# A change to a kernel

A Trainium2 kernel in Tile for eight cores. Each change is traced through the code before it is run; then its result is given, and at the end why.

## The reference

~~~python
import numpy as np
import jax
import jax.numpy as jnp
def _softmax(x, axis=-1):
    return jax.nn.softmax(x, axis=axis)
def _gelu(x):
    return jax.nn.gelu(x, approximate=True)
def _silu(x):
    return jax.nn.silu(x)
def _sigmoid(x):
    return jax.nn.sigmoid(x)
def _layernorm(x, axis=-1, eps=1e-05):
    m = jnp.mean(x, axis=axis, keepdims=True)
    v = jnp.var(x, axis=axis, keepdims=True)
    return (x - m) / jnp.sqrt(v + eps)
def _scatter_add(tgt, idx, src, axis=0):
    return tgt.at[idx].add(src)
def _segment_sum(src, seg, n):
    return jax.ops.segment_sum(src, seg, n)
kernel_name = 'mk_seq_postln_d1_jaxref_r8_26aad3'
def setup_float32(seed: int=0):
    np.random.seed(seed)
    _w = jnp.asarray
    def _L0_attn_setup():
        import jax, jax.numpy as jnp
        import numpy as np
        import math
        NUM_HEADS = 8
        D_HEAD = 128
        DEPTH = 1
        LAMBDA_INIT = 0.8 - 0.6 * math.exp(-0.3 * DEPTH)
        EPS = 1e-05
        key = jax.random.key(0)
        ks = jax.random.split(key, 10)
        B, N, D = (2, 256, 128)
        s = 0.02
        return {'X': jax.random.normal(ks[0], (B, N, D), jnp.float32), 'Wq': jax.random.normal(ks[1], (2 * D_HEAD * NUM_HEADS, D), jnp.float32) * s, 'Wk': jax.random.normal(ks[2], (2 * D_HEAD * NUM_HEADS, D), jnp.float32) * s, 'Wv': jax.random.normal(ks[3], (2 * D_HEAD * NUM_HEADS, D), jnp.float32) * s, 'Wo': jax.random.normal(ks[4], (D, 2 * D_HEAD * NUM_HEADS), jnp.float32) * s, 'lambda_q1': jax.random.normal(ks[5], (NUM_HEADS, D_HEAD), jnp.float32) * 0.1, 'lambda_k1': jax.random.normal(ks[6], (NUM_HEADS, D_HEAD), jnp.float32) * 0.1, 'lambda_q2': jax.random.normal(ks[7], (NUM_HEADS, D_HEAD), jnp.float32) * 0.1, 'lambda_k2': jax.random.normal(ks[8], (NUM_HEADS, D_HEAD), jnp.float32) * 0.1, 'rms_scale': jnp.ones((2 * D_HEAD,), jnp.float32)}
    _L0_attn_in = _L0_attn_setup()
    def _L0_ffn_setup():
        import jax, jax.numpy as jnp
        import numpy as np
        NUM_EXPERTS = 8
        EXPERT_CAPACITY = 2.0
        key = jax.random.key(0)
        k1, k2, k3, k4 = jax.random.split(key, 4)
        B, T, C, H, E = (4, 512, 128, 512, NUM_EXPERTS)
        x = jax.random.normal(k1, (B, T, C), jnp.float32)
        gate_w = jax.random.normal(k2, (C, E), jnp.float32) * 0.02
        w1 = jax.random.normal(k3, (E, C, H), jnp.float32) * 0.02
        w2 = jax.random.normal(k4, (E, H, C), jnp.float32) * 0.02
        return {'x': x, 'gate_w': gate_w, 'w1': w1, 'w2': w2}
    _L0_ffn_in = _L0_ffn_setup()
    _d = {'L0_attn_X': _L0_attn_in['X'], 'L0_attn_Wq': _L0_attn_in['Wq'], 'L0_attn_Wk': _L0_attn_in['Wk'], 'L0_attn_Wv': _L0_attn_in['Wv'], 'L0_attn_Wo': _L0_attn_in['Wo'], 'L0_attn_lambda_q1': _L0_attn_in['lambda_q1'], 'L0_attn_lambda_k1': _L0_attn_in['lambda_k1'], 'L0_attn_lambda_q2': _L0_attn_in['lambda_q2'], 'L0_attn_lambda_k2': _L0_attn_in['lambda_k2'], 'L0_attn_rms_scale': _L0_attn_in['rms_scale'], 'L0_ffn_gate_w': _L0_ffn_in['gate_w'], 'L0_ffn_w1': _L0_ffn_in['w1'], 'L0_ffn_w2': _L0_ffn_in['w2']}
    _x0 = _d['L0_attn_X']
    _d['L0_attn_X'] = jax.random.normal(jax.random.fold_in(jax.random.key(0), 1), (2, 1024, 128), dtype=_x0.dtype)
    del _x0
    return _d
def reference_float32(L0_attn_X, L0_attn_Wq, L0_attn_Wk, L0_attn_Wv, L0_attn_Wo, L0_attn_lambda_q1, L0_attn_lambda_k1, L0_attn_lambda_q2, L0_attn_lambda_k2, L0_attn_rms_scale, L0_ffn_gate_w, L0_ffn_w1, L0_ffn_w2):
    def _L0_attn_ref(X, Wq, Wk, Wv, Wo, lambda_q1, lambda_k1, lambda_q2, lambda_k2, rms_scale):
        import jax, jax.numpy as jnp
        import numpy as np
        import math
        NUM_HEADS = 8
        D_HEAD = 128
        DEPTH = 1
        LAMBDA_INIT = 0.8 - 0.6 * math.exp(-0.3 * DEPTH)
        EPS = 1e-05
        B, N, D = X.shape
        H, dh = (NUM_HEADS, D_HEAD)
        def proj(W):
            y = jnp.einsum('bnd,ed->bne', X, W)
            return y.reshape(B, N, H, 2 * dh).transpose(0, 2, 1, 3)
        Q = proj(Wq)
        K = proj(Wk)
        V = proj(Wv)
        Q1, Q2 = (Q[..., :dh], Q[..., dh:])
        K1, K2 = (K[..., :dh], K[..., dh:])
        lam1 = jnp.exp(jnp.sum(lambda_q1 * lambda_k1, axis=-1))
        lam2 = jnp.exp(jnp.sum(lambda_q2 * lambda_k2, axis=-1))
        lam = (lam1 - lam2 + LAMBDA_INIT)[None, :, None, None]
        scaling = 1.0 / math.sqrt(dh)
        A1 = jnp.einsum('bhqd,bhkd->bhqk', Q1, K1) * scaling
        A2 = jnp.einsum('bhqd,bhkd->bhqk', Q2, K2) * scaling
        attn = jax.nn.softmax(A1, axis=-1) - lam * jax.nn.softmax(A2, axis=-1)
        O = jnp.einsum('bhqk,bhkd->bhqd', attn, V)
        rms = jnp.sqrt(jnp.mean(O * O, axis=-1, keepdims=True) + EPS)
        O = O / rms * rms_scale
        O = O * (1.0 - LAMBDA_INIT)
        O = O.transpose(0, 2, 1, 3).reshape(B, N, H * 2 * dh)
        return jnp.einsum('bne,de->bnd', O, Wo)
    def _L0_ffn_ref(x, gate_w, w1, w2):
        import jax, jax.numpy as jnp
        import numpy as np
        NUM_EXPERTS = 8
        EXPERT_CAPACITY = 2.0
        B, T, C = x.shape
        E = gate_w.shape[1]
        cap = int(EXPERT_CAPACITY * T / E)
        scores = jnp.einsum('BTC,CE->BTE', x, gate_w)
        probs = jax.nn.softmax(scores, axis=-1)
        probs_et = jnp.transpose(probs, (0, 2, 1))
        top_p, top_idx = jax.lax.top_k(probs_et, cap)
        xin = jnp.take_along_axis(x[:, None, :, :], top_idx[..., None], axis=2)
        h = jax.nn.gelu(jnp.einsum('BElC,ECH->BElH', xin, w1), approximate=False)
        y = jnp.einsum('BElH,EHC->BElC', h, w2)
        y = y * top_p[..., None]
        b_idx = jnp.arange(B)[:, None, None]
        out = jnp.zeros((B, T, C), x.dtype).at[b_idx, top_idx].add(y)
        return out
    x = L0_attn_X
    x = _layernorm(x + _L0_attn_ref(x, L0_attn_Wq, L0_attn_Wk, L0_attn_Wv, L0_attn_Wo, L0_attn_lambda_q1, L0_attn_lambda_k1, L0_attn_lambda_q2, L0_attn_lambda_k2, L0_attn_rms_scale), axis=-1)
    x = _layernorm(x + _L0_ffn_ref(x, L0_ffn_gate_w, L0_ffn_w1, L0_ffn_w2), axis=-1)
    return x
_drawn_inputs = setup_float32
def setup_float32(seed=0):
    import zlib
    import numpy as np
    out = dict(_drawn_inputs(seed))
    spreads = {'L0_attn_rms_scale': (1.0, 0.2)}
    factors = {'L0_attn_lambda_k2': 3.025, 'L0_ffn_gate_w': 5.373, 'L0_ffn_w1': 4.805, 'L0_ffn_w2': 4.739}
    for name, (base, spread) in spreads.items():
        noise = np.random.default_rng([zlib.crc32(name.encode()), seed]).standard_normal(out[name].shape)
        drawn = base * np.exp(spread * noise) if base else spread * noise
        out[name] = jnp.asarray(drawn.astype(out[name].dtype))
    for name, factor in factors.items():
        out[name] = (out[name] * factor).astype(out[name].dtype)
    return out
def setup_inputs():
    return {k: jnp.asarray(v).astype(jnp.bfloat16) for k, v in setup_float32(0).items()}
def reference(**inputs):
    out = reference_float32(**{k: v.astype(jnp.float32) for k, v in inputs.items()})
    return jax.tree.map(lambda v: v.astype(jnp.bfloat16), out)
~~~

## The kernel

This version passes the check below. Parts that the changes do not touch are left out, as marked.

~~~python
import math
import concourse.bass as bass
from concourse import mybir
from concourse.libnrt import PhysicalAddress, get_dma_mask_from_physical, logical_to_physical_core_id
from concourse.masks import make_identity
F32 = mybir.dt.float32
F16 = mybir.dt.float16
BF = mybir.dt.bfloat16
ALU = mybir.AluOpType
ACTF = mybir.ActivationFunctionType
ENG = mybir.EngineType
LAMBDA_INIT = 0.8 - 0.6 * math.exp(-0.3)
SCALE = 1.0 / math.sqrt(128.0)
EPS = 1e-5
GROUP = [list(range(8))]
ROUNDS = 4
CAND = 32
S_MIN = 1.0
S_MAX = 32768.0
WAYS = CAND + 1
def input_shard_spec():
    return {"L0_attn_X": ("core_a", None, None)}
def kernel(tc, ins, outs):
    nc = tc.nc
    with tc.manual_schedule(engines={ENG.PE, ENG.Activation, ENG.DVE, ENG.Pool, ENG.SP}):
        kernel_body(tc, nc, ins, outs)
def kernel_body(tc, nc, ins, outs):
    X = ins["L0_attn_X"]
    out = outs[0]
    with tc.sbuf_pool(name="cst", bufs=1) as cst, tc.sbuf_pool(name="work", bufs=3) as work:
        wqo = cst.tile([128, 2, 128], BF, name="wqo")
        wko = cst.tile([128, 2, 128], BF, name="wko")
        wvo = cst.tile([128, 2, 128], BF, name="wvo")
        woo = cst.tile([128, 128, 2], BF, name="woo")
        wq0 = cst.tile([128, 2, 128], BF, name="wq0")
        wk0 = cst.tile([128, 2, 128], BF, name="wk0")
        xk = cst.tile([128, 8, 128], BF, name="xk")
        w1 = cst.tile([128, 8, 512], BF, name="w1")
        w2 = cst.tile([128, 8, 4, 128], BF, name="w2")
        gw = cst.tile([128, 8], BF, name="gw")
        gs = cst.tile([128, 2], BF, name="gs")
        lam4 = cst.tile([8, 4, 128], BF, name="lam4")
        Wq, Wk, Wv, Wo = (ins["L0_attn_W" + c] for c in "qkvo")
        pairs = "(p j) d -> p j d"
        warm = cst.tile([128, 256], BF, name="warm")
        idb = cst.tile([128, 128], BF, name="idb")
# ... lines 47 to 50 left out
        make_identity(nc, idb[:])
        nc.scalar.preload_act_table_set("natural_log_exp_and_others")
        pid_sp = nc.sync.partition_id()
        pid_act = nc.scalar.partition_id()
        hrow = bass.ds(pid_sp * 256, 256)
        hrow_act = bass.ds(pid_act * 256, 256)
        nc.sync.dma_start(out=wqo[:], in_=Wq[hrow, :].rearrange(pairs, j=2))
        nc.sync.dma_start(out=wko[:], in_=Wk[hrow, :].rearrange(pairs, j=2))
        nc.scalar.dma_start(out=woo[:], in_=Wo[:, hrow_act].rearrange("d (p j) -> d p j", j=2))
        nc.scalar.dma_start(out=wvo[:], in_=Wv[hrow_act, :].rearrange(pairs, j=2))
        nc.gpsimd.dma_start(out=gw[:], in_=ins["L0_ffn_gate_w"][:, :])
        nc.gpsimd.dma_start(out=gs[:], in_=ins["L0_attn_rms_scale"].rearrange("(p j) -> p j", j=2))
        for i, n in enumerate(("lambda_q1", "lambda_k1", "lambda_q2", "lambda_k2")):
            nc.sync.dma_start(out=lam4[:, i], in_=ins["L0_attn_" + n][:, :])
        idf = cst.tile([128, 128], F32, name="idf")
        idh = cst.tile([128, 136], F16, name="idh")
        onesf = cst.tile([128, 128], F32, name="onesf")
        onesb = cst.tile([128, 128], BF, name="onesb")
        onesh = cst.tile([128, 128], F16, name="onesh")
        mhalf = cst.tile([128, 2], F32, name="mhalf")
        epst = cst.tile([128, 1], F32, name="epst")
        xk1 = cst.tile([128, 8, 130], BF, name="xk1")
        nc.vector.memset(onesb[:], 1.0)
        nc.vector.memset(onesf[:], 1.0)
        nc.vector.memset(onesh[:], 1.0)
        nc.vector.memset(mhalf[:], -0.5)
        nc.vector.memset(epst[:], EPS)
        nc.vector.memset(xk1[:, :, 128:130], 1.0)
        ci = cst.tile([128, CAND], mybir.dt.int32, name="ci")
        cio = cst.tile([128, ROUNDS, CAND], F32, name="cio")
        nc.vector.tensor_copy(idf[:], idb[:])
        nc.vector.tensor_copy(idh[:, 0:128], idb[:])
        nc.gpsimd.tensor_copy(xk1[:, 0:4, 0:128], xk[:, 0:4])
        nc.gpsimd.tensor_copy(xk1[:, 4:8, 0:128], xk[:, 4:8])
        nc.gpsimd.iota(ci[:], [[1, CAND]], base=1, channel_multiplier=0)
        for r in range(ROUNDS):
            nc.gpsimd.tensor_scalar(cio[:, r], ci[:], float(WAYS) ** -(r + 1), None, op0=ALU.mult)
        allo = cst.tile([128, 8, 256], BF, name="allo")
        nc.gpsimd.memset(allo[:], 0.0)
        xoT = cst.tile([128, 256], BF, name="xoT")
        xT = cst.tile([128, 8, 128], BF, name="xT")
        M0 = cst.tile([128, 256], F16, name="M0")
        ownM = cst.tile([128, 256], F16, name="ownM")
        ownG = cst.tile([128, 264], F16, name="ownG")
        allM = cst.tile([128, 8, 256], F16, name="allM")
        allG = cst.tile([128, 8, 264], F16, name="allG")
        QT = cst.tile([128, 8, 512], F16, name="QT")
        nlam = cst.tile([128, 8], F32, name="nlam")
        acc = cst.tile([128, 2, 136], F32, name="acc")
        gsf = cst.tile([128, 2], F32, name="gsf")
        gwc = cst.tile([128, 8], F32, name="gwc")
        gwl = cst.tile([128, 8], F16, name="gwl")
        woT = cst.tile([128, 2, 136], F16, name="woT")
        rall = cst.tile([128, 8, 2, 2], F32, name="rall")
        okc = cst.tile([128, 1], F32, name="okc")
        flag = cst.tile([1, 1], mybir.dt.int32, name="flag")
        pid = nc.vector.partition_id()
        own_t = bass.ds((pid % 4) * 2, 2)
        x1 = cst.tile([128, 2, 128], F32, name="x1")
        x1b = cst.tile([128, 2, 128], BF, name="x1b")
        x1T = cst.tile([128, 256], BF, name="x1T")
        p = cst.tile([128, 2, 8], F32, name="p")
        pall = cst.tile([128, 8, 16], F32, name="pall")
        pown = cst.tile([128, 8, 2], F32, name="pown")
        tall = cst.tile([128, 8, 2], F32, name="tall")
        wm = cst.tile([128, 2, 8], F32, name="wm")
        z = cst.tile([128, 2, 128], F32, name="z")
        fin = cst.tile([128, 2, 128], BF, name="fin")
        def gate_and_x1(mv, rstd, t, heat):
            mxn = work.tile([128, 2], F32, name="mxn")
            d = work.tile([128, 2, 8], F32, name="d")
            se = work.tile([128, 2], F32, name="se")
            pe = work.tile([128, 2, 8], F32, name="pe")
            rse = work.tile([128, 2], F32, name="rse")
            nc.vector.tensor_reduce(mxn[:], acc[:, :, 128:136], axis=mybir.AxisListType.X, op=ALU.max)
            nc.vector.tensor_tensor(
                d[:], acc[:, :, 128:136], mxn[:].unsqueeze(2).to_broadcast([128, 2, 8]), op=ALU.subtract
            )
            nc.vector.tensor_tensor(d[:], d[:], rstd[:].unsqueeze(2).to_broadcast([128, 2, 8]), op=ALU.mult)
            nc.scalar.activation(pe[:], d[:], ACTF.Exp)
            for j in range(2):
                nc.vector.tensor_scalar(
                    x1b[:, j], acc[:, j, 0:128], mv[:, j, 0:1], rstd[:, j : j + 1], op0=ALU.subtract, op1=ALU.mult
                )
            nc.vector.tensor_reduce(se[:], pe[:], axis=mybir.AxisListType.X, op=ALU.add)
            nc.vector.reciprocal(rse[:], se[:])
            nc.vector.tensor_tensor(p[:], pe[:], rse[:].unsqueeze(2).to_broadcast([128, 2, 8]), op=ALU.mult)
            for j in range(2):
                nc.tensor.transpose(t[:, j * 128 : j * 128 + 128], x1b[:, j], idb[:])
            nc.vector.tensor_copy(x1T[:], t[:])
            for j in range(2):
                nc.gpsimd.tensor_scalar(
                    x1[:, j], acc[:, j, 0:128], mv[:, j, 0:1], rstd[:, j : j + 1], op0=ALU.subtract, op1=ALU.mult
                )
        def norm(rs, lam, us, js, P):
# ... lines 146 to 148 left out
            for j in js:
                t1[j] = work.tile([128, 128], F32, tag="t1%d" % j, name="t1")
                nc.vector.tensor_scalar(
                    t1[j][:], us[j][:, 1, 0:128], rs[:, j, 1:2], lam, op0=ALU.mult, op1=ALU.mult
                )
            for j in js:
                nc.vector.scalar_tensor_tensor(
                    out=P[:, j], in0=us[j][:, 0, 0:128], scalar=rs[:, j, 0:1], in1=t1[j][:],
                    op0=ALU.mult, op1=ALU.add,
                )
        def safe_attention():
            with tc.sbuf_pool(name="fb", bufs=1) as fb, tc.psum_pool(name="fp", bufs=1) as fp:
                xTf = fb.tile([128, 8, 128], F32, name="xTf")
                xoTf = fb.tile([128, 256], F32, name="xoTf")
# ... lines 163 to 165 left out
                t = fp.tile([128, 2, 8], F32, tag="a", name="fg")
# ... lines 167 to 171 left out
                with tc.For_i(0, 8, 1) as h:
                    rows = bass.ds(h * 256, 256)
                    wq = fb.tile([128, 2, 128], BF, tag="wq", name="wq")
                    wk = fb.tile([128, 2, 128], BF, tag="wk", name="wk")
                    nc.sync.dma_start(out=wq[:], in_=Wq[rows, :].rearrange("(m p) d -> p m d", m=2))
                    nc.sync.dma_start(out=wk[:], in_=Wk[rows, :].rearrange("(m p) d -> p m d", m=2))
                    us = fb.tile([128, 2, 2, 129], F32, tag="us", name="us")
                    for m in range(2):
                        Mf = fb.tile([128, 128], F32, tag="Mf", name="Mf")
                        Qf = fb.tile([128, 256], F32, tag="Qf", name="Qf")
                        t = fp.tile([128, 128], F32, tag="a", name="fm")
                        nc.tensor.matmul(t[:], lhsT=wq[:, m], rhs=wk[:, m], start=True, stop=True)
                        nc.vector.tensor_copy(Mf[:], t[:])
                        t = fp.tile([128, 256], F32, tag="b", name="fq")
                        nc.tensor.matmul(t[:], lhsT=Mf[:], rhs=xoTf[:], start=True, stop=True)
                        nc.vector.tensor_copy(Qf[:], t[:])
                        for j in range(2):
                            s = fp.tile([128, 2, 512], F32, tag="s", name="fs")
# ... lines 190 to 194 left out
                            mx = fb.tile([128, 1], F32, tag="mx", name="mx")
                            e = fb.tile([128, 8, 128], F16, tag="e", name="fe")
                            eT = fb.tile([128, 8, 128], F16, tag="eT", name="feT")
                            sv = s[:].rearrange("p k n -> p (k n)")
                            nc.vector.tensor_reduce(mx[:], sv, axis=mybir.AxisListType.X, op=ALU.max)
                            nc.vector.tensor_scalar(mx[:], mx[:], -SCALE, None, op0=ALU.mult)
                            nc.scalar.activation(
                                e[:].rearrange("p t q -> p (t q)"), sv, ACTF.Exp, scale=SCALE, bias=mx[:]
                            )
                            t = fp.tile([128, 8, 128], F16, tag="b", name="fet")
# ... lines 205 to 207 left out
                            u = fp.tile([128, 129], F32, tag="a", name="fu")
# ... lines 209 to 213 left out
                    P = fb.tile([128, 2, 128], F16, tag="P", name="fP")
                    PT = fb.tile([128, 2, 128], F16, tag="PT", name="fPT")
                    ss = fb.tile([128, 2], F32, tag="ss", name="fss")
                    junk = fb.tile([128, 128], F32, tag="junk", name="fjunk")
                    rs = fb.tile([128, 2, 2], F32, tag="rs", name="frs")
                    lam = fb.tile([128, 1], F32, tag="lam", name="flam")
                    nc.vector.tensor_copy(lam[:], nlam[:, bass.ds(h, 1)])
                    norm(rs, lam[:], [us[:, j] for j in range(2)], (0, 1), P)
                    t = fp.tile([128, 2, 128], F16, tag="a", name="ftp")
# ... lines 223 to 225 left out
                    for j in range(2):
                        gn = fp.tile([128, 264], F32, tag="b", name="fgn")
                        nc.tensor.matmul(
                            gn[:], lhsT=PT[:, j], rhs=allG[:, bass.ds(h, 1)].rearrange("p o f -> p (o f)"),
                            start=True, stop=True,
                        )
                        nc.vector.tensor_tensor_reduce(
                            out=junk[:], in0=gn[:, 0:128], in1=P[:, j], scale=1.0 / 256, scalar=EPS,
                            op0=ALU.mult, op1=ALU.add, accum_out=ss[:, j : j + 1],
                        )
                        nc.scalar.activation(ss[:, j : j + 1], ss[:, j : j + 1], ACTF.Ln)
                        nc.scalar.activation(ss[:, j : j + 1], ss[:, j : j + 1], ACTF.Exp, scale=-0.5)
                        nc.vector.scalar_tensor_tensor(
                            out=acc[:, j], in0=gn[:, 128:264], scalar=ss[:, j : j + 1], in1=acc[:, j],
                            op0=ALU.mult, op1=ALU.add,
                        )
                st = fb.tile([128, 2, 6], F32, name="fst")
                mv = fb.tile([128, 2, 2], F32, name="fmv")
                rstd = fb.tile([128, 2], F32, name="frstd")
# ... lines 245 to 249 left out
                gate_and_x1(mv, rstd, fp.tile([128, 256], BF, tag="a", name="fx1"), None)
        with tc.psum_pool(name="pS", bufs=3) as pS, tc.psum_pool(name="pU", bufs=3) as pU, tc.psum_pool(
            name="pM", bufs=1
        ) as pM:
            def misc(shape, dt, tag="mA", name="misc"):
                return pM.tile(shape, dt, tag=tag, name=name)
            def heat(n):
                t = pU.tile([128, 256], F32, tag="U", name="heat")
                for _ in range(n):
                    nc.tensor.matmul(t[:], lhsT=warm[:, 0:128], rhs=warm[:], start=True, stop=True)
            def maps(dst, wq, wk):
                ts = [misc([128, 128], F32, tag=tag, name="pmap") for tag in ("mA", "mB")]
                for j in range(2):
                    for m in range(2):
                        nc.tensor.matmul(
                            ts[m][:], lhsT=wq[m * 64 : m * 64 + 64, j], rhs=wk[m * 64 : m * 64 + 64, j],
                            start=(j == 0), stop=(j == 1),
                        )
                nc.scalar.copy(dst[:, 0:128], ts[0][:])
                nc.vector.tensor_copy(dst[:, 128:256], ts[1][:])
            def own_maps():
                maps(ownM, wqo, wko)
            def own_gate():
                nc.vector.tensor_copy(gsf[:], gs[:])
                t = misc([128, 8], F32, tag="mB", name="pgm")
                nc.tensor.matmul(t[:], lhsT=onesb[:], rhs=gw[:], start=True, stop=True)
                nc.vector.scalar_tensor_tensor(
                    out=gwc[:], in0=t[:], scalar=-1.0 / 128, in1=gw[:], op0=ALU.mult, op1=ALU.add
                )
                nc.vector.tensor_copy(idh[:, 128:136], gwc[:])
            def own_wo():
                t = misc([128, 2, 136], F32, tag="mA", name="pwo")
                for j in range(2):
                    nc.tensor.matmul(t[:, j], lhsT=woo[:, :, j], rhs=idh[:], start=True, stop=True)
                for j in range(2):
                    nc.vector.tensor_scalar(
                        woT[:, j], t[:, j], gsf[:, j : j + 1], 1.0 - LAMBDA_INIT, op0=ALU.mult, op1=ALU.mult
                    )
            def own_gn():
                t = misc([128, 264], F32, tag="mB", name="pgn")
                for j in range(2):
                    nc.tensor.matmul(t[:, 0:128], lhsT=wvo[:, j], rhs=wvo[:, j], start=(j == 0), stop=(j == 1))
                for j in range(2):
                    nc.tensor.matmul(t[:, 128:264], lhsT=wvo[:, j], rhs=woT[:, j], start=(j == 0), stop=(j == 1))
                nc.vector.tensor_copy(ownG[:], t[:])
            pid_pe = nc.tensor.partition_id()
            heat(5)
            maps(M0, wq0, wk0)
            heat(2)
            own_gate()
            tq = pS.tile([128, 2, 128], BF, tag="S", name="pxo")
            for j in range(2):
                nc.tensor.transpose(
                    tq[:, j], xk[:, bass.ds((pid_pe % 4) * 2 + j, 1), :].rearrange("p o d -> p (o d)"), idb[:]
                )
            nc.vector.tensor_copy(xoT[:], tq[:].rearrange("p j q -> p (j q)"))
            def emit_q(h, src):
                if h == 0:
                    for m, eng in ((0, nc.scalar.copy), (1, nc.vector.tensor_copy)):
                        t = misc([128, 256], F32, tag="mA" if m == 0 else "mB", name="pq0")
                        nc.tensor.matmul(
# ... lines 311 to 314 left out
                t = pS.tile([128, 512], F32, tag="S", name="pq")
# ... lines 316 to 321 left out
            tk = [pS.tile([128, 4, 128], BF, tag="S", name="pxk") for _ in range(2)]
# ... lines 323 to 331 left out
            ls = cst.tile([8, 2], F32, name="ls")
            le = cst.tile([8, 2], F32, name="le")
            def lam_a():
                pr = work.tile([8, 128], F32, name="pr")
                for i in range(2):
                    nc.vector.tensor_tensor_reduce(
                        out=pr[:], in0=lam4[:, 2 * i], in1=lam4[:, 2 * i + 1], scale=1.0, scalar=0.0,
                        op0=ALU.mult, op1=ALU.add, accum_out=ls[:, i : i + 1],
                    )
                nc.scalar.activation(le[:], ls[:], ACTF.Exp)
                nc.vector.tensor_tensor(gwl[:], gwc[:], idh[:, 128:136], op=ALU.subtract)
            def lam_b():
                nl8 = cst.tile([8, 1], F32, name="nl8")
# ... lines 345 to 347 left out
                dl = cst.tile([8, 8], F32, name="dl")
                nc.vector.tensor_scalar(dl[:], idf[0:8, 0:8], nl8[:], None, op0=ALU.mult)
                t = misc([128, 3, 8], F32, name="plam")
                nc.tensor.matmul(t[:, 0], lhsT=onesf[0:8, :], rhs=dl[:], start=True, stop=True)
# ... lines 352 to 359 left out
            U = {}
            E = {}
            PP = {}
            def qk(i):
                h, kt = divmod(i, 8)
                s = pS.tile([128, 512], F32, tag="S", name="S")
                if h < 7:
                    nc.tensor.matmul(s[:], lhsT=xT[:, kt], rhs=QT[:, h], start=True, stop=True)
                else:
                    j, u = divmod(kt, 4)
                    qv = QT[:, h].rearrange("p (m j q) -> p m j q", m=2, j=2)[:, :, j]
# ... lines 371 to 375 left out
                e = work.tile([128, 4, 128], F16, tag="E", bufs=8, name="E")
                nc.scalar.activation(e[:].rearrange("p a q -> p (a q)"), s[:], ACTF.Exp, scale=SCALE)
                E[i] = e
            def pv(i):
                h, kt = divmod(i, 8)
                if kt == 0:
                    U[h] = [pU.tile([128, 2, 129], F32, tag="U", name="U") for _ in range(2)]
                e = E.pop(i)
                if h < 7:
                    todo = [(j, m, kt, m * 2 + j) for j in range(2) for m in range(2)]
                else:
                    j, u = divmod(kt, 4)
                    todo = [(j, m, 2 * u + k, k * 2 + m) for k in range(2) for m in range(2)]
# ... lines 389 to 393 left out
            def us_copy(h):
                us = work.tile([128, 2, 2, 129], F32, tag="us", name="us")
                for j in range(2):
                    nc.vector.tensor_copy(us[:, j], U[h][j][:])
                PP[h] = [us]
            def post_norm(h):
                P = work.tile([128, 2, 128], F16, tag="P", name="P")
                norm(rall[:, h], nlam[:, h : h + 1], [PP[h][0][:, j] if h < 6 else U[h][j][:] for j in range(2)], (0, 1), P)
                PP[h] = [P]
            def post_t(h):
                P = PP[h][0]
                tp = misc([128, 2, 128], F16, tag="mA", name="tp")
                for j in range(2):
                    nc.tensor.transpose(tp[:, j], P[:, j], idh[:, 0:128])
                PT = work.tile([128, 2, 128], F16, tag="PT", name="PT")
                nc.scalar.copy(PT[:], tp[:])
                PP[h].append(PT)
            def post_gn(h):
                P, PT = PP[h]
                ss = work.tile([128, 2], F32, tag="ss", name="ss")
                gns = []
                for j in range(2):
                    gn = misc([128, 264], F32, tag="mA" if j == 0 else "mB", name="gn")
                    nc.tensor.matmul(gn[:], lhsT=PT[:, j], rhs=allG[:, h], start=True, stop=True)
                    gns.append(gn)
                for j in range(2):
                    junk = work.tile([128, 128], F32, tag="junk", name="junk")
                    nc.vector.tensor_tensor_reduce(
                        out=junk[:], in0=gns[j][:, 0:128], in1=P[:, j], scale=1.0 / 256, scalar=EPS,
                        op0=ALU.mult, op1=ALU.add, accum_out=ss[:, j : j + 1],
                    )
                r = work.tile([128, 2], F32, tag="r", name="r")
                nc.gpsimd.tensor_tensor(r[:], ss[:], mhalf[:], op=ALU.pow)
                PP[h] = [gns, r]
            def post_acc(h):
                gns, r = PP[h]
                for j in range(2):
                    nc.vector.scalar_tensor_tensor(
                        out=acc[:, j], in0=gns[j][:, 128:264], scalar=r[:, j : j + 1], in1=acc[:, j],
                        op0=ALU.mult, op1=ALU.add,
                    )
            P7 = work.tile([128, 2, 128], F16, tag="P", name="P")
            PT7 = work.tile([128, 2, 128], F16, tag="PT", name="PT")
            ss7 = work.tile([128, 2], F32, tag="ss", name="ss")
            r7 = work.tile([128, 2], F32, tag="r", name="r")
            st = work.tile([128, 2, 6], F32, tag="st", name="st")
            mv = work.tile([128, 2, 2], F32, tag="mv", name="mv")
            rstd = work.tile([128, 2], F32, name="rstd1")
            gn7 = {}
            def last_norm(j):
                norm(rall[:, 7], nlam[:, 7:8], [U[7][k][:] for k in range(2)], (j,), P7)
            def last_t(j):
                tp = pS.tile([128, 128], F16, tag="S", name="tp7")
                nc.tensor.transpose(tp[:], P7[:, j], idh[:, 0:128])
                nc.scalar.copy(PT7[:, j], tp[:])
            def last_gn(j):
                gn = gn7[j] = pS.tile([128, 264], F32, tag="S", name="gn7")
                nc.tensor.matmul(gn[:], lhsT=PT7[:, j], rhs=allG[:, 7], start=True, stop=True)
            def last_ss(j):
                junk = work.tile([128, 128], F32, tag="junk", name="junk")
                nc.vector.tensor_tensor_reduce(
                    out=junk[:], in0=gn7[j][:, 0:128], in1=P7[:, j], scale=1.0 / 256, scalar=EPS,
                    op0=ALU.mult, op1=ALU.add, accum_out=ss7[:, j : j + 1],
                )
            def last_r(j):
                nc.scalar.activation(r7[:, j : j + 1], ss7[:, j : j + 1], ACTF.Ln)
                nc.scalar.activation(r7[:, j : j + 1], r7[:, j : j + 1], ACTF.Exp, scale=-0.5)
            def last_acc(j):
                nc.vector.scalar_tensor_tensor(
                    out=acc[:, j], in0=gn7[j][:, 128:264], scalar=r7[:, j : j + 1], in1=acc[:, j],
                    op0=ALU.mult, op1=ALU.add,
                )
                nc.vector.bn_stats(st[:, j], acc[:, j, 0:128])
                nc.vector.bn_aggr(mv[:, j], st[:, j])
                nc.scalar.activation(rstd[:, j : j + 1], mv[:, j, 1:2], ACTF.Ln, bias=epst[:])
                nc.scalar.activation(rstd[:, j : j + 1], rstd[:, j : j + 1], ACTF.Exp, scale=-0.5)
            NT = 64
            LAG = 3
# ... lines 472 to 526 left out
            last_gn(0)
            heat(5)
            last_norm(1)
            last_t(1)
            last_ss(0)
            last_r(0)
            heat(2)
            last_gn(1)
            post_acc(6)
            okr = work.tile([128, 32], F32, name="okr")
            rv = rall[:].rearrange("p h j m -> p (h j m)")
            nc.vector.tensor_scalar(okr[:], rv, 1.0 / S_MAX, None, op0=ALU.is_ge)
            nc.vector.scalar_tensor_tensor(
                out=okr[:], in0=rv, scalar=1.0 / S_MIN, in1=okr[:], op0=ALU.is_le, op1=ALU.mult, accum_out=okc[:]
            )
            okp = misc([1, 1], F32, tag="mA", name="okp")
            nc.tensor.matmul(okp[:], lhsT=okc[:], rhs=onesf[:, 0:1], start=True, stop=True)
            last_ss(1)
            last_r(1)
            last_acc(0)
            nc.vector.tensor_scalar(flag[:], okp[:], 128 * 32 - 0.5, None, op0=ALU.is_lt)
            last_acc(1)
            heat(14)
            gate_and_x1(mv, rstd, pS.tile([128, 256], BF, tag="S", name="x1Tp"), heat)
            unsafe = nc.values_load(flag[0:1, 0:1], min_val=0, max_val=1)
        with tc.If(unsafe > 0, preferred_fallthrough_block=False):
            safe_attention()
        with tc.collective(replica_groups=GROUP, shared_outs=[pall[:]], sems=1) as cc:
            (recv,) = cc.sems
            cc.remote_dma_broadcast_einops(
                pall[:], p[:].rearrange("p j e -> p (j e)"), remote_sem=recv, repeat="R p f -> S p R f"
            )
            cc.wait_inc(recv, 16, acquire=[pall[:]])
        with tc.psum_pool(name="pg", bufs=1, reuse_waits="tile") as pg, tc.psum_pool(
            name="ph", bufs=3, reuse_waits="tile"
        ) as ph, tc.psum_pool(name="py", bufs=1, reuse_waits="tile") as py:
            def heat2(n):
                t = py.tile([128, 256], F32, tag="Y2", name="heat2")
                for _ in range(n):
                    nc.tensor.matmul(t[:], lhsT=warm[:, 0:128], rhs=warm[:], start=True, stop=True)
            heat2(5)
            Ys = cst.tile([128, 8, 2, 128], BF, name="Ys")
            hts = {}
            Y = {}
            def ytile(e, j):
                if e < 6:
                    if e % 2 == 0 and j == 0:
                        Y[e // 2] = py.tile([128, 2, 2, 128], F32, tag="Y%d" % (e // 2), name="Y")
                    return Y[e // 2][:, e % 2, j]
                if e == 6:
                    Y[3 + j] = py.tile([128, 2, 128], F32, tag="Y%d" % j, name="Y")
                return Y[3 + j][:, e % 2]
            def f1(e, k2):
                if k2 == 0:
                    hts[e] = work.tile([128, 4, 256], BF, tag="hT", name="hT")
                t = ph.tile([128, 2, 256], F32, tag="h", name="h")
                for k in range(2):
                    nc.tensor.matmul(
                        t[:, k], lhsT=w1[:, e, bass.ds(2 * k2 + k, 128, 4)], rhs=x1T[:], start=True, stop=True
                    )
                nc.scalar.activation(hts[e][:, 2 * k2 : 2 * k2 + 2], t[:], ACTF.Gelu)
            def f2(e, j):
                y = ytile(e, j)
                for k in range(4):
                    nc.tensor.matmul(
                        y, lhsT=hts[e][:, k, j * 128 : j * 128 + 128], rhs=w2[:, e, k],
                        start=(k == 0), stop=(k == 3),
                    )
            def ys(g):
                nc.scalar.copy(Ys[:, 2 * g : 2 * g + 2], Y[g][:])
            resid = {}
            base = {}
            kks = {}
            cmps = {}
            def search_init():
                for b in range(2):
                    resid[b] = work.tile([128, 8], F32, tag="resid%d" % b, name="resid")
                    nc.vector.tensor_copy(
                        resid[b][:].rearrange("p (r j) -> p r j", j=2),
                        pall[:].rearrange("p r (j e) -> p r j e", j=2)[:, 4 * b : 4 * b + 4, :, bass.ds(pid, 1)]
                        .rearrange("p r j o -> p r (j o)"),
                    )
            def search_cmp(r, b):
                cmp = cmps[b] = work.tile([128, 8, CAND], F16, tag="cmp%d" % b, name="cmp")
                nc.vector.tensor_tensor(
                    cmp[:], resid[b][:].unsqueeze(2).to_broadcast([128, 8, CAND]),
                    cio[:, r].unsqueeze(1).to_broadcast([128, 8, CAND]), op=ALU.is_ge,
                )
            def search_cnt(r, b):
                step = float(WAYS) ** -(r + 1)
                cmp = cmps[b]
                cnt = pg.tile([128, CAND], F32, tag="g%d" % b, name="cnt")
                for k in range(8):
                    nc.tensor.matmul(cnt[:], lhsT=onesh[:], rhs=cmp[:, k], start=(k == 0), stop=(k == 7))
                kk = work.tile([128, 1], F32, tag="kk%d" % b, name="kk")
                cj = work.tile([128, CAND], F32, tag="cj", name="cj")
                nc.vector.tensor_scalar(cj[:], cnt[:], 255.5, 0.0, op0=ALU.is_ge, op1=ALU.add, accum_out=kk[:])
                if r + 1 < ROUNDS:
                    ksn = work.tile([128, 1], F32, tag="ks%d" % b, name="ks")
                    new = work.tile([128, 8], F32, tag="resid%d" % b, name="resid")
                    nc.vector.scalar_tensor_tensor(
                        out=new[:], in0=kk[:].to_broadcast([128, 8]), scalar=-step, in1=resid[b][:],
                        op0=ALU.mult, op1=ALU.add,
                    )
                    resid[b] = new
                    nc.gpsimd.tensor_scalar(ksn[:], kk[:], step, base.get(b, 0.0), op0=ALU.mult, op1=ALU.add)
                    base[b] = ksn[:, 0:1]
                else:
                    nc.vector.tensor_scalar(thr2[:, b : b + 1], kk[:], step, base[b], op0=ALU.mult, op1=ALU.add)
            thr2 = cst.tile([128, 2], F32, name="thr2")
            def thresholds():
                with tc.collective(replica_groups=GROUP, shared_outs=[tall[:]], sems=1) as cc:
                    (recv,) = cc.sems
                    cc.remote_dma_broadcast_einops(tall[:], thr2[:], remote_sem=recv, repeat="R p f -> S p R f")
                    cc.wait_inc(recv, 16, acquire=[tall[:]])
                tv = tall[:, :, bass.ds(pid // 4, 1)].rearrange("p e o -> p o e").to_broadcast([128, 2, 8])
                nc.vector.tensor_tensor(wm[:], p[:], tv, op=ALU.is_ge)
                nc.vector.tensor_tensor(wm[:], wm[:], p[:], op=ALU.mult)
            search_init()
            search_cmp(0, 0)
# ... lines 647 to 651 left out
            for n in range(3, 20):
                if n < 16:
                    f1(n // 2, n % 2)
                if 3 <= n < 3 + 2 * ROUNDS:
                    r, b = divmod(n - 3, 2)
                    search_cnt(r, b)
                    if r + 1 < ROUNDS:
                        search_cmp(r + 1, b)
                m = n - 4
                if m >= 0:
                    f2(m // 2, m % 2)
                    if m in (3, 7, 11):
                        ys(m // 4)
                if n == 3 + 2 * ROUNDS:
                    thresholds()
            D = cst.tile([128, 2, 8, 128], F16, name="D")
            def diag(j, e, eng):
                if eng is nc.scalar:
                    nc.scalar.activation(D[:, j, e], idh[:, 0:128], ACTF.Copy, scale=wm[:, j, e : e + 1])
                else:
                    eng.tensor_scalar(D[:, j, e], idh[:, 0:128], wm[:, j, e : e + 1], None, op0=ALU.mult)
            nc.scalar.preload_act_table_set("natural_log_exp_and_others")
            for j in range(2):
                for e in range(8):
                    diag(j, e, nc.gpsimd if e == 7 else nc.vector)
            for j in range(2):
                nc.vector.tensor_copy(Ys[:, 6:8, j], Y[3 + j][:])
            zp = [pg.tile([128, 128], F32, tag="g%d" % j, name="zp") for j in range(2)]
            st = work.tile([128, 2, 6], F32, tag="st", name="st2")
            mv = work.tile([128, 2, 2], F32, tag="mv", name="mv2")
            rstd = work.tile([128, 2], F32, name="rstd2")
            for es in ((0, 6), (6, 8)):
                for j in range(2):
                    for e in range(*es):
                        nc.tensor.matmul(zp[j][:], lhsT=D[:, j, e], rhs=Ys[:, e, j], start=(e == 0), stop=(e == 7))
            for j in range(2):
                nc.vector.tensor_tensor(z[:, j], zp[j][:], x1[:, j], op=ALU.add)
            for j in range(2):
                nc.vector.bn_stats(st[:, j], z[:, j])
# ... lines 691 to 694 left out
            for j in range(2):
                nc.vector.tensor_scalar(
                    fin[:, j], z[:, j], mv[:, j, 0:1], rstd[:, j : j + 1], op0=ALU.subtract, op1=ALU.mult
                )
        parts = [slice(0, 48), slice(48, 96), slice(96, 128)]
        with tc.collective(replica_groups=GROUP, shared_outs=[allo[:]], sems=3) as cc:
            for arm in tc.SwitchCoreId([ENG.Pool]):
# ... lines 702 to 709 left out
                for part, sem in zip(parts, cc.sems):
                    cc.remote_dma(
                        allo[part, rank], fin[part].rearrange("p j d -> p (j d)"), remote_sem=sem, pid=chip[0].pnc,
                        routing_id=chip[0].rid, dma_engine_mask=masks[rank],
                    )
# ... lines 715 to 723 left out
~~~

## The check

Each version is built for the chip and then run in the instruction-level simulator with its race detector on. The run must end, and the outputs must be finite and agree with the reference within bounds. A version can fail by a data race, a semaphore race, a deadlock, NaN or inf, wrong values, a read of memory that it has not written, or a refusal by the build. The simulator fills memory that was never written with NaN and refuses most reads of bytes that still belong to an earlier tile. Tile gives a tile its slot at its first write; tiles of one tag take their slots in the order in which the code first writes them, while other ready work may be reordered; a deadlock over slots is found when the kernel is built.

## Change 1, to the kernel above

~~~diff
--- before.py
+++ after.py
@@ -17,7 +17,7 @@
 CAND = 32
 S_MIN = 1.0
 S_MAX = 32768.0
-WAYS = CAND + 1
+SLACK = 1.0 / 64
 def input_shard_spec():
     return {"L0_attn_X": ("core_a", None, None)}
 def kernel(tc, ins, outs):
@@ -76,15 +76,14 @@
         nc.vector.memset(mhalf[:], -0.5)
         nc.vector.memset(epst[:], EPS)
         nc.vector.memset(xk1[:, :, 128:130], 1.0)
-        ci = cst.tile([128, CAND], mybir.dt.int32, name="ci")
-        cio = cst.tile([128, ROUNDS, CAND], F32, name="cio")
+        ci = cst.tile([128, CAND, 8], mybir.dt.int32, name="ci")
+        cand = cst.tile([128, CAND, 8], F16, name="cand")
         nc.vector.tensor_copy(idf[:], idb[:])
         nc.vector.tensor_copy(idh[:, 0:128], idb[:])
         nc.gpsimd.tensor_copy(xk1[:, 0:4, 0:128], xk[:, 0:4])
         nc.gpsimd.tensor_copy(xk1[:, 4:8, 0:128], xk[:, 4:8])
-        nc.gpsimd.iota(ci[:], [[1, CAND]], base=1, channel_multiplier=0)
-        for r in range(ROUNDS):
-            nc.gpsimd.tensor_scalar(cio[:, r], ci[:], float(WAYS) ** -(r + 1), None, op0=ALU.mult)
+        nc.gpsimd.iota(ci[:], [[1, CAND], [0, 8]], base=1, channel_multiplier=0)
+        nc.gpsimd.tensor_copy(cand[:], ci[:])
         allo = cst.tile([128, 8, 256], BF, name="allo")
         nc.gpsimd.memset(allo[:], 0.0)
         xoT = cst.tile([128, 256], BF, name="xoT")
@@ -105,6 +104,7 @@
         okc = cst.tile([128, 1], F32, name="okc")
         flag = cst.tile([1, 1], mybir.dt.int32, name="flag")
         pid = nc.vector.partition_id()
+        pid_pool = nc.gpsimd.partition_id()
         own_t = bass.ds((pid % 4) * 2, 2)
         x1 = cst.tile([128, 2, 128], F32, name="x1")
         x1b = cst.tile([128, 2, 128], BF, name="x1b")
@@ -546,8 +546,9 @@
             last_acc(0)
             nc.vector.tensor_scalar(flag[:], okp[:], 128 * 32 - 0.5, None, op0=ALU.is_lt)
             last_acc(1)
-            heat(14)
+            heat(24)
             gate_and_x1(mv, rstd, pS.tile([128, 256], BF, tag="S", name="x1Tp"), heat)
+            heat(4)
             unsafe = nc.values_load(flag[0:1, 0:1], min_val=0, max_val=1)
         with tc.If(unsafe > 0, preferred_fallthrough_block=False):
             safe_attention()
@@ -594,43 +595,55 @@
                     )
             def ys(g):
                 nc.scalar.copy(Ys[:, 2 * g : 2 * g + 2], Y[g][:])
-            resid = {}
+            u32 = {}
+            u16 = {}
             base = {}
-            kks = {}
             cmps = {}
             def search_init():
                 for b in range(2):
-                    resid[b] = work.tile([128, 8], F32, tag="resid%d" % b, name="resid")
-                    nc.vector.tensor_copy(
-                        resid[b][:].rearrange("p (r j) -> p r j", j=2),
-                        pall[:].rearrange("p r (j e) -> p r j e", j=2)[:, 4 * b : 4 * b + 4, :, bass.ds(pid, 1)]
-                        .rearrange("p r j o -> p r (j o)"),
+                    pb = pall[:].rearrange("p r (j e) -> p r j e", j=2)[:, 4 * b : 4 * b + 4, :, bass.ds(pid, 1)]
+                    u16[b] = work.tile([128, 8], F16, tag="ua%d" % b, name="u16")
+                    nc.vector.tensor_scalar(
+                        u16[b][:].rearrange("p (r j) -> p r j", j=2), pb.rearrange("p r j o -> p r (j o)"),
+                        float(CAND), None, op0=ALU.mult,
+                    )
+                for b in range(2):
+                    pb = pall[:].rearrange("p r (j e) -> p r j e", j=2)[:, 4 * b : 4 * b + 4, :, bass.ds(pid_pool, 1)]
+                    u32[b] = work.tile([128, 8], F32, tag="ub%d" % b, name="u32")
+                    nc.gpsimd.tensor_scalar(
+                        u32[b][:].rearrange("p (r j) -> p r j", j=2), pb.rearrange("p r j o -> p r (j o)"),
+                        float(CAND), None, op0=ALU.mult,
                     )
             def search_cmp(r, b):
-                cmp = cmps[b] = work.tile([128, 8, CAND], F16, tag="cmp%d" % b, name="cmp")
+                cmp = cmps[b] = work.tile([128, CAND, 8], F16, tag="cmp%d" % b, name="cmp")
                 nc.vector.tensor_tensor(
-                    cmp[:], resid[b][:].unsqueeze(2).to_broadcast([128, 8, CAND]),
-                    cio[:, r].unsqueeze(1).to_broadcast([128, 8, CAND]), op=ALU.is_ge,
+                    cmp[:], u16[b][:].unsqueeze(1).to_broadcast([128, CAND, 8]), cand[:], op=ALU.is_ge
                 )
             def search_cnt(r, b):
-                step = float(WAYS) ** -(r + 1)
+                step = float(CAND) ** -(r + 1)
                 cmp = cmps[b]
                 cnt = pg.tile([128, CAND], F32, tag="g%d" % b, name="cnt")
                 for k in range(8):
-                    nc.tensor.matmul(cnt[:], lhsT=onesh[:], rhs=cmp[:, k], start=(k == 0), stop=(k == 7))
+                    nc.tensor.matmul(cnt[:], lhsT=onesh[:], rhs=cmp[:, :, k], start=(k == 0), stop=(k == 7))
                 kk = work.tile([128, 1], F32, tag="kk%d" % b, name="kk")
                 cj = work.tile([128, CAND], F32, tag="cj", name="cj")
-                nc.vector.tensor_scalar(cj[:], cnt[:], 255.5, 0.0, op0=ALU.is_ge, op1=ALU.add, accum_out=kk[:])
+                nc.vector.tensor_scalar(
+                    cj[:], cnt[:], 255.5, -SLACK / CAND, op0=ALU.is_ge, op1=ALU.add, accum_out=kk[:]
+                )
                 if r + 1 < ROUNDS:
-                    ksn = work.tile([128, 1], F32, tag="ks%d" % b, name="ks")
-                    new = work.tile([128, 8], F32, tag="resid%d" % b, name="resid")
-                    nc.vector.scalar_tensor_tensor(
-                        out=new[:], in0=kk[:].to_broadcast([128, 8]), scalar=-step, in1=resid[b][:],
-                        op0=ALU.mult, op1=ALU.add,
-                    )
-                    resid[b] = new
-                    nc.gpsimd.tensor_scalar(ksn[:], kk[:], step, base.get(b, 0.0), op0=ALU.mult, op1=ALU.add)
-                    base[b] = ksn[:, 0:1]
+                    ua = work.tile([128, 8], F16, tag="ua%d" % b, name="u16")
+                    nc.vector.tensor_scalar(
+                        ua[:], u32[b][:], kk[:], float(CAND), op0=ALU.subtract, op1=ALU.mult
+                    )
+                    ub = work.tile([128, 8], F32, tag="ub%d" % b, name="u32")
+                    nc.gpsimd.tensor_scalar(
+                        ub[:], u32[b][:], kk[:], float(CAND), op0=ALU.subtract, op1=ALU.mult
+                    )
+                    u16[b] = ua
+                    u32[b] = ub
+                    ks = work.tile([128, 1], F32, tag="ks%d" % b, name="ks")
+                    nc.gpsimd.tensor_scalar(ks[:], kk[:], step, base.get(b, 0.0), op0=ALU.mult, op1=ALU.add)
+                    base[b] = ks[:, 0:1]
                 else:
                     nc.vector.tensor_scalar(thr2[:, b : b + 1], kk[:], step, base[b], op0=ALU.mult, op1=ALU.add)
             thr2 = cst.tile([128, 2], F32, name="thr2")
@@ -670,12 +683,12 @@
                     nc.scalar.activation(D[:, j, e], idh[:, 0:128], ACTF.Copy, scale=wm[:, j, e : e + 1])
                 else:
                     eng.tensor_scalar(D[:, j, e], idh[:, 0:128], wm[:, j, e : e + 1], None, op0=ALU.mult)
+            for j in range(2):
+                for e in range(8):
+                    diag(j, e, nc.gpsimd if e >= 6 else nc.vector)
+            nc.scalar.copy(Ys[:, 6:8, 0], Y[3][:])
             nc.scalar.preload_act_table_set("natural_log_exp_and_others")
-            for j in range(2):
-                for e in range(8):
-                    diag(j, e, nc.gpsimd if e == 7 else nc.vector)
-            for j in range(2):
-                nc.vector.tensor_copy(Ys[:, 6:8, j], Y[3 + j][:])
+            nc.vector.tensor_copy(Ys[:, 6:8, 1], Y[4][:])
             zp = [pg.tile([128, 128], F32, tag="g%d" % j, name="zp") for j in range(2)]
             st = work.tile([128, 2, 6], F32, tag="st", name="st2")
             mv = work.tile([128, 2, 2], F32, tag="mv", name="mv2")
~~~

### Trace

1. Hunks in order.
   - `WAYS` goes and `SLACK = 1/64` comes.
   - `cio` goes. `ci` becomes [128,32,8] int32 and `cand` is a new F16 [128,32,8].
   - `pid_pool` is new.
   - `heat(14)` becomes `heat(24)`, and `heat(4)` is added after `gate_and_x1` (tag "U").
   - The search keeps `u16` (F16, tags ua0/ua1) and `u32` (F32, tags ub0/ub1). `cmp` is [128,32,8], the rhs is `cmp[:, :, k]`, the base is 32 with slack, and tags `kk` and `ks` remain.
   - At the tail, diag experts 6 and 7 go to Pool, `Y[3]` is copied by ScalarE and `Y[4]` by VectorE, and the table preload moves after the ScalarE copy.

2. Constants. `iota` with `[[1, CAND], [0, 8]]`, base 1, writes 32 x 8 = 256 int32 values, each of 1..32 eight times, which fills `ci`. `cand` is then copied by Pool to F16, where 1..32 are exact. Both tiles are in SBUF, so Pool may use them. `cio` has no printed reader left, and the new code uses neither `WAYS` nor `kks`. Growth is under 1 KiB per partition. Names close.

3. Extra heat. Does `heat(4)` hold a slot that something needs? Tag "U" has three slots, U[7] holds two, and the heat tile takes a slot at its first matmul. The readers of U[7] are the two `last_norm` calls, printed earlier. The 24 and 4 matmuls write the same [128,256] F32 region with start and stop set, and nobody reads them. No data dependency leads from the heat to the If. No cycle is shown.

4. The initial values. VectorE reads `pall` through `bass.ds(pid, 1)` with its own register, and Pool through `pid_pool`, which comes from `nc.gpsimd.partition_id()`. Could Pool read `pall` before it arrives? The bytes are covered by `cc.wait_inc(recv, 16, acquire=[pall[:]])`, and later readers of the acquired tile are ordered by Tile, whichever engine they run on. Each `u16[b]` write covers 4 x 2 = 8 elements through its rearranged view, so no element stays unwritten.

5. The compare. `u16[b]` is broadcast over CAND to [128,32,8] against `cand` of the same shape, and the output is F16 0 or 1. The matmul takes `cmp[:, :, k]`, 32 columns with a step of 8 elements, partitions from dim 0, and `onesh` F16 stationary. `cnt` is [128,32] F32, 128 bytes in one bank, with start at k=0 and stop at k=7. The sum covers 128 x 8 = 1024 tokens of a batch, and cap = 2 x 1024 / 8 = 256, matching 255.5. Correct geometry.

6. Slots. Tags ua and ub have 3 slots and are written four times per batch (the initial one and r = 0, 1, 2). The fourth ua write, at r=2, needs the initial `u16`, last read by `search_cmp(0, b)`. The fourth ub write needs the initial `u32`, read by the r=0 `ua` and `ub` instructions. Both are long past, so no cycle. The last `u32` is written and never read, which is harmless. `ks` is written three times, and `base[b]` at r=3 reads the third.

7. Arithmetic of the slack. With `kk` = k - 1/64, taking the accumulator as the sum of 32 elements each lowered by 1/2048, does F16 rounding push the threshold too high? Between 16 and 32 the F16 spacing is 1/64, so rounding moves a value by at most 1/128. A true threshold residue lies in [k - 1/128, k+1). Subtracting `kk` leaves [1/128, 1 + 1/64), and times 32 gives [0.25, 32.5), inside candidates 1..32 with floor 0 allowed. That recurrence closes. What `accum_out` does with the second scalar is not stated by the Trainium skill; under the elementwise sum, the threshold value is good to about 32^-4, near 1e-6.

8. Range of F16. The threshold token stays in range; what about the other tokens of the same tile? The recurrence is applied to all 8 columns: `ua[:], u32[b][:], kk[:], float(CAND), op0=ALU.subtract, op1=ALU.mult`.
   - Initially u = 32p, at most 32.
   - After r=0, u = 1024(p - base), at most about 1024 in size.
   - After r=1, u = 32768(p - base), at most about 32800, below 65504.
   - After r=2, u = 1048576(p - base). F16 holds 65504, so any token with |p - threshold| above about 0.0625 exceeds it.

9. Do such tokens exist? The branch `if r + 1 < ROUNDS` is taken at r = 2, since 3 < 4, so the third `ua` is written and is read by `search_cmp(3, b)`. The gate weights have scale 0.02 x 5.373, about 0.107. The normalized token has norm about sqrt(128) = 11.3, so logits have a spread near 1.2. Softmax over 8 experts gives a mean of 0.125. The top-quarter threshold lies near 0.15 to 0.2, while the largest probabilities exceed 0.4 and many lie under 0.05. With p = 0.4 and threshold 0.17, u is about 241000; with p = 0.02 it is about -157000. Both are beyond 65504, so a plain cast writes +inf and -inf. This holds on every core and on every schedule.

10. Does the infinity change the numbers? `inf >= c` is 1 and `-inf >= c` is 0, which are the right answers, so `cmp` would be finite and the counts right. The final threshold would be unharmed. What is left is that infinities appear on the way, in `u16`. The old F32 `resid` never grew at all, because its candidates shrank instead. Whether the cast saturates is not stated by the Trainium skill.

11. Tail. ScalarE copies `Y[3]` to `Ys[:, 6:8, 0]` and VectorE copies `Y[4]` to `Ys[:, 6:8, 1]`. The tiles have tags Y0 and Y1 and disjoint destinations, and both engines may read PSUM. Tile orders them after `f2(7, 0)` and `f2(7, 1)`. All 16 diag blocks are still written, Pool taking experts 6 and 7 from SBUF operands only. The later Ln/Exp use follows the moved preload on the ScalarE queue.

12. Weighing. No race, slot cycle or illegal operand was found. The slack depends on how the accumulator treats the second scalar. The certain event is the F16 overflow of the third `ua`, met before any output; it is harmless to the values but is an infinity on the way. The forecast is a failure by infinity, with a pass possible if the cast saturates or only outputs are judged.

Verdict before the run: it produces NaN or inf (chance of passing: 36 in 100).

### Result

The version produced NaN or inf.

~~~text
concourse.bass_interp.WorkerFailure: Worker process crashed during simulation: 1 (exit code 1), 2 (exit code 1), 3 (exit code 1), 4 (exit code 1), 5 (exit code 1), 6 (exit code 1), 7 (exit code 1), 8 (exit code 1)
Worker 1 raised bass_rust.NonfiniteError: u16_1602 has 28032 nonfinite elements, 85.546875%
(The other workers' errors are in this exception's `raised`, and on stderr.)
~~~

## Trying a fix

Steps 8 and 9 found it. `u16_1602` fits the third F16 `ua` as `search_cmp(3, b)` reads it: 28032 is 85.546875% of 32768, the broadcast 128 x 32 x 8, hence 876 of 1024 values. Repair: bound `u32` before its third scaling.

~~~diff
--- before.py
+++ after.py
@@ -640,4 +640,6 @@
                         ub[:], u32[b][:], kk[:], float(CAND), op0=ALU.subtract, op1=ALU.mult
                     )
+                    if r + 2 < ROUNDS:
+                        nc.gpsimd.tensor_scalar(ub[:], ub[:], 1024.0, -1024.0, op0=ALU.min, op1=ALU.max)
                     u16[b] = ua
                     u32[b] = ub
~~~

With `u32` held in [-1024, 1024] before each later round, `ua` stays within about 33800 in size, below 65504. A token clipped high still passes all 32 candidates and one clipped low fails all, while the threshold token lies far inside. Pool works in place on SBUF, one new instruction in two rounds and no new slot. The remaining risk is the slack, should `accum_out` treat its second scalar otherwise, which the infinity would have hidden. Chance of passing: 86 in 100.

The patched version passed the check.

The run confirms that bounding `u32` removes the infinities and that the outputs agree in the simulator; the patched version was not run on a chip. It cures the overflow with compare results unchanged and the F16 compare kept, at the price of two Pool instructions per batch. The one at r = 1 does the work; the one at r = 0 clips at most about 0.5. The pass does not show how `accum_out` treats `-SLACK / CAND`.

## Why change 1 failed

In the simulator a float operand of a VectorE instruction like this one must be finite when the instruction reads it, even where that instruction is a comparison that would absorb an infinity; the rule comes from the message. In the older kernel F32 `resid` never grew; its candidates shrank.

On a chip (not run) only the checker objects: `u16` feeds nothing but `is_ge`, where either infinity, or a saturated value, gives the correct 1 or 0.

The trace in hindsight. The verdict was right; steps 8 to 10 decided it, and the taken branch at r = 2 and the limit 65504 hold. Step 3 is loose: each `heat` call takes a `pU` tile of its own, so the 24 and the 4 matmuls need not write one region, and of the `last_norm` calls only `last_norm(1)` is printed; neither point touches the outcome. Step 9's sample probabilities were an estimate; the failing run shows that tokens so far from the base are common, though not their values. Two doubts are settled: the simulator's F16 cast does not saturate, and operands on the way are judged, not outputs alone. The doubt in step 7 about `accum_out` with a second scalar stays open: the patched version keeps that line and passes, which shows only that the outcome on these inputs is within bounds.

To carry over. When a search is rewritten to rescale its residue each round and store it in F16, check the range of every element, not just the one at the threshold, and bound the residue before each rescaling whose F16 result is read and could pass 65504 in size.
